# A change to a kernel

A Trainium2 kernel in Tile. Each change is traced through the code before it is run; then its result is given, and at the end why.

## The inputs

From the reference program:

~~~python
kernel_name = 'mk_adaln_d1_jaxref_r2_e56152'
_drawn_inputs = setup_inputs
def setup_inputs(seed: int=0):
    np.random.seed(seed)
    _w = jnp.asarray
    def _L0_attn_setup():
        import jax, jax.numpy as jnp
        import numpy as np
        EPS = 1e-12
        key = jax.random.key(seed)
        k1, k2 = jax.random.split(key)
        b, n, d = (4, 2048, 512)
        x = jax.random.normal(k1, (b, n, d), dtype=jnp.float32)
        W_qkva = jax.random.normal(k2, (3 * d, d), dtype=jnp.float32) * 0.02
        gamma = jnp.ones((d,), dtype=jnp.float32)
        return {'x': x, 'W_qkva': W_qkva, 'gamma': gamma}
    _L0_attn_in = _L0_attn_setup()
    def _L0_ffn_setup():
        import jax, jax.numpy as jnp
        import numpy as np
        BLOCK = 16
        _GRID = jnp.array([0.0, 0.5, 1.0, 1.5, 2.0, 3.0, 4.0, 6.0], dtype=jnp.float32)
        _MID = jnp.array([0.25, 0.75, 1.25, 1.75, 2.5, 3.5, 5.0], dtype=jnp.float32)
        def fp4_quant_dequant(x):
            shape = x.shape
            xb = x.reshape(shape[:-1] + (shape[-1] // BLOCK, BLOCK))
            scale = jnp.max(jnp.abs(xb), axis=-1, keepdims=True) / 6.0
            scale = jnp.maximum(scale, jnp.float32(1e-12))
            xn = xb / scale
            idx = jnp.searchsorted(_MID, jnp.abs(xn))
            q = _GRID[idx] * jnp.sign(xn) * scale
            return q.reshape(shape)
        def fp4_linear(x, w):
            xq = fp4_quant_dequant(x)
            wq = fp4_quant_dequant(w)
            return jnp.einsum('bsk,nk->bsn', xq, wq)
        key = jax.random.key(seed)
        k1, k2, k3, k4 = jax.random.split(key, 4)
        H, I = (512, 1408)
        x = jax.random.normal(k1, (4, 2048, H), dtype=jnp.float32)
        w_gate = jax.random.normal(k2, (I, H), dtype=jnp.float32) * 0.02
        w_up = jax.random.normal(k3, (I, H), dtype=jnp.float32) * 0.02
        w_down = jax.random.normal(k4, (H, I), dtype=jnp.float32) * 0.02
        return {'x': x, 'w_gate': w_gate, 'w_up': w_up, 'w_down': w_down}
    _L0_ffn_in = _L0_ffn_setup()
    _L0_c = _w((lambda *s: np.random.randn(*s).astype(np.float32) * 0.05)(2, 512))
    _L0_wmod = _w((lambda *s: np.random.randn(*s).astype(np.float32) * 0.05)(512, 6 * 512) * 512 ** (-0.5))
    _d = {'L0_attn_x': _L0_attn_in['x'], 'L0_attn_W_qkva': _L0_attn_in['W_qkva'], 'L0_attn_gamma': _L0_attn_in['gamma'], 'L0_ffn_w_gate': _L0_ffn_in['w_gate'], 'L0_ffn_w_up': _L0_ffn_in['w_up'], 'L0_ffn_w_down': _L0_ffn_in['w_down'], 'L0_c': _L0_c, 'L0_wmod': _L0_wmod}
    _x0 = _d['L0_attn_x']
    _d['L0_attn_x'] = jax.random.normal(jax.random.fold_in(jax.random.key(seed), 1), (2, 4096, 512), dtype=_x0.dtype)
    del _x0
    return _d
def setup_inputs(seed=0):
    import zlib
    import numpy as np
    out = dict(_drawn_inputs(seed))
    spreads = {'L0_attn_gamma': (1.0, 0.6)}
    factors = {'L0_ffn_w_gate': 2.689}
    for name, (base, spread) in spreads.items():
        noise = np.random.default_rng([zlib.crc32(name.encode()), seed]).standard_normal(out[name].shape)
        drawn = base * np.exp(spread * noise) if base else spread * noise
        out[name] = jnp.asarray(drawn.astype(out[name].dtype))
    for name, factor in factors.items():
        out[name] = (out[name] * factor).astype(out[name].dtype)
    return out
~~~

## The kernel

This version passes the check below. Parts that the changes do not touch are left out, as marked.

~~~python
from contextlib import ExitStack
import concourse.bass as bass
import concourse.tile as tile
from concourse import mybir
from concourse._compat import with_exitstack
F32 = mybir.dt.float32
F16 = mybir.dt.float16
BF16 = mybir.dt.bfloat16
U16 = mybir.dt.uint16
AF = mybir.ActivationFunctionType
ALU = mybir.AluOpType
AX = mybir.AxisListType
PSUM = bass.MemoryType.PSUM
DRAM = bass.MemoryType.DRAM
P = 128
D = 512
KC = D // P
B = 2
N = 4096
INTER = 1408
IC = INTER // P
QB = 16
NBX = D // QB
NBH = INTER // QB
TB = 512
BPB = N // TB
NBLK = B * BPB
NT = B * N // P
CHUNKS = [(0, 512), (512, 1024), (1024, 1408)]
WIDE = [(j, n1 - n0) for j, (n0, n1) in enumerate(CHUNKS)]
TIE = 1.0 + 3.0 * 2.0**-23
UNTIE = 1.0 - 3.0 * 2.0**-23
MAGIC = 2.0**22
FLOOR = 1.25 * MAGIC
WPEAK = 2.0**11
XGAIN = 2.0**8
# ... lines 37 to 49 left out
):
    nc = tc.nc
    V, A, G, T, S = nc.vector, nc.scalar, nc.gpsimd, nc.tensor, nc.sync
    const = ctx.enter_context(tc.tile_pool(name="const", bufs=1))
    work = ctx.enter_context(tc.tile_pool(name="work", bufs=2))
    small = ctx.enter_context(tc.tile_pool(name="small", bufs=3))
    dram = ctx.enter_context(tc.tile_pool(name="dram", bufs=1, space=DRAM))
    psm = ctx.enter_context(tc.tile_pool(name="psm", bufs=1, space=PSUM))
    pst = ctx.enter_context(tc.tile_pool(name="pst", bufs=2, space=PSUM))
    modd = [dram.tile([B, D], F32, name=f"modd_{s}") for s in range(6)]
    def ctile(shape, dtype, name, tag=None):
        return const.tile(shape, dtype, name=name, tag=tag or name)
    def bank(j, shape=(P, TB)):
        return psm.tile(list(shape), F32, name="mm", tag=f"mm{j}")
    def side(shape):
        return pst.tile(list(shape), F32, name="sd", tag="sd")
    mhalf = ctile([P, 4], F32, "mhalf")
    V.memset(mhalf, -0.5)
    phalf = ctile([P, 4], F32, "phalf")
# ... lines 69 to 71 left out
    def blocks(ap):
        return ap.rearrange("p (b k) -> p b k", k=QB)
    def spread(ap, nb):
        return ap.unsqueeze(2).to_broadcast([P, nb, QB])
    def flat(ap):
        return ap.rearrange("p a d -> p (a d)")
    ring = None
    def quant(src, sb, rt, nb, hl, late=False):
        inv = small.tile([P, nb], F32, name="inv", tag=f"inv{nb}", bufs=2)
        V.reciprocal(inv, sb)
        sh = small.tile([P, nb], BF16, name="sh", tag=f"sh{nb}", bufs=2)
        A.activation(sh, sb, AF.Copy, scale=rt)
        yield
        pool, w = (ring, INTER) if nb == NBH else (work, D)
        xn = pool.tile([P, w], F32, name="xn", tag=f"xn{w}", bufs=1)[:, : nb * QB]
        V.tensor_tensor(blocks(xn), blocks(src), spread(inv, nb), ALU.mult)
        sl = small.tile([P, nb], F32, name="sl", tag=f"sl{nb}", bufs=2)
# ... lines 89 to 91 left out
        she = pool.tile([P, w], BF16, name="she", tag=f"she{w}", bufs=1)[:, : nb * QB]
# ... lines 93 to 96 left out
        A.activation(a, xn, AF.Abs, scale=MAGIC)
        if late:
            A.activation(blocks(she), spread(sh, nb), AF.Copy, scale=WPEAK)
        sle = pool.tile([P, w], F16, name="sle", tag=f"sle{w}", bufs=1)[:, : nb * QB]
        A.activation(blocks(sle), spread(sl, nb), AF.Copy, scale=WPEAK)
        yield
        V.scalar_tensor_tensor(out=xn, in0=a, scalar=FLOOR, in1=xn, op0=ALU.max, op1=ALU.add)
        yield
        nq = hl[:, 0, :]
        V.scalar_tensor_tensor(out=nq, in0=a, scalar=FLOOR, in1=xn, op0=ALU.max, op1=ALU.subtract)
# ... lines 107 to 110 left out
    def run(steps):
        for _ in steps:
            pass
    def act_scales(am, nb, gain, ncol, got):
        sb = small.tile([P, nb], F32, name="sb", tag=f"sb{nb}", bufs=2)
        V.tensor_scalar(sb, am, 6e-12, TIE / 6.0, ALU.max, ALU.mult)
        rms = small.tile([P, 1], F32, name="rms", tag=f"rms{nb}")
        V.tensor_reduce(rms, sb, AX.X, ALU.max)
        rt = small.tile([P, 1], F32, name="rt", tag=f"rt{nb}")
        V.reciprocal(rt, rms)
        u = small.tile([P, ncol], F32, name="u", tag=f"u{nb}", bufs=5)
        A.activation(u, gain, AF.Copy, scale=rms)
        got += [sb, rt, u]
    def block_max(am, src):
        V.tensor_reduce(
            am, src.rearrange("p (b k) -> p b k", k=QB), AX.X, ALU.max, apply_absolute_value=True
        )
    def moments(xt):
        st = small.tile([P, 6], F32, name="st", tag="st")
        V.bn_stats(st, xt)
        return st
    def mean_rstd(st):
        mv = small.tile([P, 2], F32, name="mv", tag="mv", bufs=5)
        V.bn_aggr(mv, st)
        rstd = small.tile([P, 1], F32, name="rstd", tag="rstd", bufs=5)
        G.tensor_scalar(rstd, mv[:, 1:2], 1e-5, None, ALU.add)
        G.tensor_tensor(rstd, rstd, mhalf[:, 0:1], ALU.pow)
        return mv[:, 0:1], rstd
    def center(xt, mean, scale):
        h = load_tile()
        V.scalar_tensor_tensor(
            out=h, in0=xt, scalar=mean, in1=scale, op0=ALU.subtract, op1=ALU.mult
        )
        return h
    def shift(h, rstd, by):
        V.scalar_tensor_tensor(out=h, in0=h, scalar=rstd, in1=by, op0=ALU.mult, op1=ALU.add)
    def new_hl():
        return work.tile([P, 2, D], F16, name="hl", tag="hl", bufs=4)
    def load_tile():
        return work.tile([P, D], F32, name="ld", tag="ld", bufs=6)
    pa = ExitStack()
    apool = pa.enter_context(tc.tile_pool(name="apool", bufs=1))
    def atile(shape, dtype, name, bufs=1):
        return apool.tile(shape, dtype, name=name, tag=name, bufs=bufs)
    scratch = [ctile([P, INTER * KC], F32, f"scratch{j}", tag=f"weights{j}") for j in range(3)]
    def piece(j, n, w):
        return scratch[j][:, n * D : (n + w) * D]
    wm = {}
    for s, (j, n) in {1: (0, 0), 0: (0, KC), 2: (1, 0), 3: (1, KC), 4: (0, 0), 5: (0, KC)}.items():
        wm[s] = piece(j, n, KC).rearrange("p (k e) -> p k e", k=KC)
    wq = {divmod(n, 3): piece(2, n, 1) if n < 11 else piece(1, 2 * KC, 1) for n in range(12)}
    cT = atile([P, KC, B], F32, "cT")
    sc = atile([P, KC, B], F32, "sc")
    with nc.allow_non_contiguous_dma(reason="c is 4 KB"):
        for b in range(B):
            S.dma_start(cT[:, :, b], c[b].rearrange("(k p) -> p k", p=P))
    warm = atile([P, 4], F32, "warm")
    A.activation(warm, mhalf, AF.Sigmoid)
    A.activation(sc, cT, AF.Sigmoid)
    V.tensor_mul(sc, sc, cT)
    def load_part(e, part):
        S.dma_start(wq[e, part], w_qkva[part * D + e * P : part * D + (e + 1) * P, :])
    def load_mod(s, pieces=1):
        w = KC // pieces
        for k in range(0, KC, w):
            S.dma_start(
                wm[s][:, k : k + w, :],
                wmod[k * P : (k + w) * P, s * D : (s + 1) * D].rearrange("(k p) e -> p k e", p=P),
            )
    def mod_spread(s, b):
        pm = side((P, D))
        for k in range(KC):
            T.matmul(
                pm,
                sc[:, k, b : b + 1].to_broadcast([P, P]),
                wm[s][:, k, :],
                start=k == 0,
                stop=k == KC - 1,
            )
        return pm
    def mod_rows(s):
        pm = side((P, D))
        for k in range(KC):
            T.matmul(pm[:B, :], sc[:, k, :], wm[s][:, k, :], start=k == 0, stop=k == KC - 1)
        return s, pm[:B, :]
    def mod_columns(s):
        pm = side((P, KC, B))
        for e in range(KC):
            for k in range(KC):
                T.matmul(
                    pm[:, e, :],
                    wm[s][:, k, e * P : (e + 1) * P],
                    sc[:, k, :],
                    start=k == 0,
                    stop=k == KC - 1,
                )
        return pm
    def signed_floor(dst, src, mag):
        A.activation(mag, src, AF.Abs)
        V.tensor_scalar(dst, src, 0.0, 2.0, ALU.is_ge, ALU.mult)
        V.tensor_scalar(mag, mag, 0.25, None, ALU.max)
        V.scalar_tensor_tensor(
            out=dst, in0=dst, scalar=1.0, in1=mag, op0=ALU.subtract, op1=ALU.mult
        )
    def mod_store(s, pm, tag="row"):
        row = apool.tile([B, D], F32, name="row", tag=tag, bufs=1)
        if s == 5:
            signed_floor(row, pm, apool.tile([B, D], F32, name="mag", tag="y", bufs=3))
        else:
            A.activation(row, pm, AF.Copy, bias=1.0 if s in (1, 4) else 0.0)
        G.dma_start(modd[s], row)
    def mod_load(s, b, tag):
        t = ctile([P, D], F32, f"mod{s}_{b}", tag=tag)
        S.dma_start(t, modd[s][b : b + 1, :].to_broadcast([P, D]))
        return t
    gam = ctile([P, D], F32, "gam", tag="mod_gb")
    wqT = atile([P, 2 * KC, 3 * D], F16, "wqT")
    us = atile([P, KC, 3], F32, "us")
    rs = atile([P, KC, 3], F32, "rs")
    gq = atile([P, KC, B], F32, "gq")
    def load_qkva(e):
        for part in (2, 1, 0):
            load_part(e, part)
    def gamma_qkva(e, part, engine=G):
        engine.tensor_tensor(wq[e, part], wq[e, part], gam, ALU.mult)
    def square_qkva(e, part):
        sq = work.tile([P, D], BF16, name="sq", tag="sq", bufs=1)
        A.activation(sq, wq[e, part], AF.Square, accum_out=us[:, e, part : part + 1])
    def inverse_qkva(e, a=0, b=3):
        V.tensor_scalar(rs[:, e, a:b], us[:, e, a:b], 1e-36, 2.0**-28, ALU.max, ALU.mult)
        G.tensor_tensor(rs[:, e, a:b], rs[:, e, a:b], mhalf[:, : b - a], ALU.pow)
    def scale_qkva(e):
        inverse_qkva(e)
        gain_qkva(e)
    def gain_qkva(e):
        V.tensor_scalar(
            us[:, e, :], us[:, e, :], 1e-36, 2.0**-28 / (XGAIN * XGAIN), ALU.max, ALU.mult
        )
        G.tensor_tensor(us[:, e, :], us[:, e, :], phalf[:, :3], ALU.pow)
    whl = {}
    def hi_qkva(e, part, on_act):
        w = wq[e, part]
        hl = whl[e, part] = new_hl()
        rsc = rs[:, e, part : part + 1]
        if on_act:
            A.activation(hl[:, 0, :], w, AF.Copy, scale=rsc)
        else:
            V.tensor_scalar(hl[:, 0, :], w, rsc, None, ALU.mult)
    def lo_qkva(e, part):
        w = wq[e, part]
        hl = whl.pop((e, part))
        r = part * KC + e
        V.scalar_tensor_tensor(
            out=hl[:, 1, :],
            in0=w,
            scalar=rs[:, e, part : part + 1],
            in1=hl[:, 0, :],
            op0=ALU.mult,
            op1=ALU.subtract,
        )
        S.dma_start_transpose(wqT[:, :, r * P : (r + 1) * P], flat(hl))
    PARTS = (2, 1, 0)
    xld, xstat, xh, xrows = {}, {}, {}, {}
    def norm_load(g):
        i, t = divmod(g, KC)
        if i not in xrows:
            xrows[i] = apool.tile([P, KC, D], F32, name="xr", tag="xr", bufs=4)
        xld[g] = xrows[i][:, t, :]
        b, t0 = divmod(g * P, N)
        S.dma_start(xld[g], x[b, t0 : t0 + P, :])
    def norm_moments(g):
        xstat[g] = moments(xld[g])
    def norm_stats(g):
        xstat[g] = mean_rstd(xstat[g])
    def norm_center(g):
        xh[g] = center(xld.pop(g), xstat[g][0], ca[g * P // N])
    def norm_shift(g):
        shift(xh[g], xstat.pop(g)[1], sa[g * P // N])
    def norm_square(g):
        h = xh[g]
        sq = work.tile([P, D], BF16, name="sq", tag="sq", bufs=1)
        ss = small.tile([P, 1], F32, name="ss", tag="ss")
        A.activation(sq, h, AF.Square, accum_out=ss)
        xh[g] = h, ss
    def norm_gain(g, engine=V):
        h, ss = xh[g]
        engine.tensor_scalar(ss, ss, 1e-24, 1.0 / (D * XGAIN * XGAIN), ALU.max, ALU.mult)
        rn = small.tile([P, 1], F32, name="rn", tag="rn")
        G.tensor_tensor(rn, ss, mhalf[:, 0:1], ALU.pow)
        xh[g] = h, rn
    def norm_hi(g):
        h, rn = xh[g]
        hl = new_hl()
        A.activation(hl[:, 0, :], h, AF.Copy, scale=rn)
        xh[g] = h, rn, hl
    def norm_lo(g, xT):
        h, rn, hl = xh.pop(g)
        V.scalar_tensor_tensor(
            out=hl[:, 1, :], in0=h, scalar=rn, in1=hl[:, 0, :], op0=ALU.mult, op1=ALU.subtract
        )
        t = g % KC
        S.dma_start_transpose(xT[:, :, t * P : (t + 1) * P], flat(hl))
    def new_xT():
        return apool.tile([P, 2 * KC, TB], F16, name="xT", tag="xT", bufs=2)
    carry = [None] * KC
    PASSES = [(0, 0), (0, 1), (1, 0)]
    def mix(i, xT, e):
        ps = [bank(3 * (e % 2) + j) for j in range(3)]
        width = P if i == 0 and e == 0 else TB
        for t in range(0, TB, width):
            for pp, part in zip(ps, PARTS):
                r = part * KC + e
                n = 0
                for k in range(KC):
                    for wp, xp in PASSES:
                        T.matmul(
                            pp[:, t : t + width],
                            wqT[:, wp * KC + k, r * P : (r + 1) * P],
                            xT[:, xp * KC + k, t : t + width],
                            start=n == 0,
                            stop=n == 3 * KC - 1,
                        )
                        n += 1
        return i, e, ps
    def gates(i, e, ps):
        sig = apool.tile([P, TB], F32, name="sig", tag="sig", bufs=1)
        A.activation(sig, ps[0], AF.Sigmoid, scale=us[:, e, 2:3])
        return i, e, ps, sig
    def scan(i, e, ps, sig):
        y = apool.tile([P, TB], F32, name="y", tag="y", bufs=3)
        init = 0.0 if i % BPB == 0 else carry[e]
        V.tensor_tensor_scan(out=y, data0=sig, data1=ps[1], initial=init, op0=ALU.mult, op1=ALU.add)
        if i % BPB != BPB - 1:
            cy = small.tile([P, 1], F32, name="cy", tag="cy", bufs=8)
            A.copy(cy, y[:, TB - 1 : TB])
            carry[e] = cy
        return i, e, ps, y
    def read_out(i, e, ps, y):
        b = i // BPB
        V.scalar_tensor_tensor(
            out=y, in0=ps[2], scalar=gq[:, e, b : b + 1], in1=y, op0=ALU.mult, op1=ALU.mult
        )
        return i, e, y
    def halves(i, e, y):
        yh = apool.tile([P, 2, TB], U16, name="yh", tag="yh", bufs=1)
        A.copy(yh, y.bitcast(U16).rearrange("p (t h) -> p h t", h=2))
        yt = apool.tile([P, 2, KC, P], U16, name="yt", tag="yt", bufs=2)
        S.dma_start_transpose(
            yt.rearrange("p h t e -> p (h t) e"), yh.rearrange("p h t -> p (h t)")
        )
        return i, e, y, yt
    def joined(i, e, y, yt):
        A.copy(
            y.bitcast(U16).rearrange("p (t e h) -> p t e h", t=KC, h=2),
            yt.rearrange("p h t e -> p t e h"),
        )
        return i, e, y
    def residual(i, e, y):
        xs = xrows[i][:, :, e * P : (e + 1) * P]
        G.tensor_tensor(xs, xs, y.rearrange("p (t e) -> p t e", t=KC), ALU.add)
        b, t0 = divmod(i * TB, N)
        G.dma_start(
            out[b, t0 : t0 + TB, e * P : (e + 1) * P].rearrange("(t p) d -> p t d", p=P), xs
        )
# ... lines 375 to 379 left out
    def load_rows(w, i):
        wt = load_tile()
        S.dma_start(wt, w[i * P : (i + 1) * P, :])
        return wt
    def load_down(i, j):
        n0, n1 = CHUNKS[j]
        wt = load_tile()[:, : n1 - n0]
        S.dma_start(wt, w_down[i * P : (i + 1) * P, n0:n1])
        return wt
    def weight_max(wt, am, col, first):
        block_max(am, wt)
        V.tensor_scalar(am, am, 6e-12, TIE / 6.0, ALU.max, ALU.mult)
        if first:
            V.tensor_reduce(gsum[:, col : col + 1], am, AX.X, ALU.max)
        else:
            m = small.tile([P, 1], F32, name="gm", tag="gm")
            V.tensor_reduce(m, am, AX.X, ALU.max)
            V.tensor_tensor(gsum[:, col : col + 1], gsum[:, col : col + 1], m, ALU.max)
    gmax = dram.tile([P, 3], F32, name="gmax")
    peaks = []
    def collect_max():
        G.dma_start(gmax, gsum)
    def spread_max():
        gall = apool.tile([P, P, 3], F32, name="gall", tag="row", bufs=1)
        G.dma_start(gall, gmax.unsqueeze(0).to_broadcast([P, P, 3]))
        peaks.append(gall)
    def finish_max():
        gs = small.tile([P, 3], F32, name="gs", tag="gs", bufs=1)
        V.tensor_reduce(gs, peaks.pop().rearrange("p q c -> p c q"), AX.X, ALU.max)
        V.reciprocal(rwk, gs)
        un = UNTIE * UNTIE / (WPEAK * WPEAK)
        V.tensor_scalar(ugu, gs[:, 0:2], un, None, ALU.mult)
        V.tensor_scalar(ud, gs[:, 2:3], un, None, ALU.mult)
    wts = {}
    def weights(name, j, shape):
        if name not in wts:
            wts[name] = ctile(shape, F16, name, tag=f"weights{j}")
        return wts[name]
    def quant_rows(wt, i, am, col):
        dst = weights(("wgT", "wuT")[col], col, [P, 2 * KC, INTER])
        hl = new_hl()
        yield from quant(wt, am, rwk[:, col : col + 1], NBX, hl, late=True)
        S.dma_start_transpose(dst[:, :, i * P : (i + 1) * P], flat(hl))
    def wd_chunk(wp, k):
        j = k * P // 512
        n0, n1 = CHUNKS[j]
        return 2 * (n0 // P) + wp * ((n1 - n0) // P) + k - n0 // P
# ... lines 427 to 430 left out
        hl = new_hl().rearrange("p a d -> p (a d)")[:, : 2 * w]
# ... lines 432 to 455 left out
    def load_units(items):
        got = []
        for kind, arg in items:
            if kind in ("max", "rows"):
                got.append((kind, arg, load_rows(arg[2], arg[0])))
            elif kind in ("maxd", "down"):
                got.append((kind, arg, load_down(*arg)))
            else:
                got.append((kind, arg, None))
        return got
    def prep_gain(e):
        for part in (0, 1):
            V.tensor_tensor(
                gq[:, e, :], gq[:, e, :], us[:, e, part : part + 1].to_broadcast([P, B]), ALU.mult
            )
    qx, x1s, xst, gbs = {}, {}, {}, {}
    mods = {}
    def mods_for(b):
        if b not in mods:
            mods[b] = (mod_load(4, b, f"mod_c{b}"), mod_load(3, b, f"mod_s{b}"))
        return mods[b]
    def load_x1(i):
        x1 = load_tile()
        b, t0 = divmod(i * P, N)
        S.dma_start(x1, out[b, t0 : t0 + P, :])
        return x1
    def stats_x(x1):
        sq = work.tile([P, D], BF16, name="sq", tag="sq", bufs=1)
        nm = small.tile([P, 1], F32, name="nm", tag="nm", bufs=5)
        A.activation(sq, x1, AF.Copy, scale=-1.0 / D, accum_out=nm)
        sq = work.tile([P, D], BF16, name="sq", tag="sq", bufs=1)
        ss = small.tile([P, 1], F32, name="vs", tag="vs")
        A.activation(sq, x1, AF.Square, bias=nm, accum_out=ss)
        rstd = small.tile([P, 1], F32, name="rstd", tag="rstd", bufs=5)
        G.tensor_scalar(rstd, ss, 1.0 / D, 1e-5, ALU.mult, ALU.add)
        G.tensor_tensor(rstd, rstd, mhalf[:, 0:1], ALU.pow)
        return nm, rstd
    def quant_x(i, x1, st):
        scale, by = mods_for(i * P // N)
        nm, rstd = st
        h = x1
        V.scalar_tensor_tensor(out=h, in0=h, scalar=nm, in1=scale, op0=ALU.add, op1=ALU.mult)
# ... lines 498 to 500 left out
        am = small.tile([P, NBX], F32, name="amx", tag="amx")
        block_max(am, h)
        yield
        got = []
        act_scales(am, NBX, ugu, 2, got)
        sb, rt, u = got
        hl = new_hl()
        yield from quant(h, sb, rt, NBX, hl)
        x2T = work.tile([P, 2 * KC, P], F16, name="x2T", tag="x2T", bufs=3)
        S.dma_start_transpose(x2T, flat(hl))
        qx[i] = x2T, u
    class Unit:
        def __init__(self, kind, arg, wt):
            self.kind, self.arg, self.wt = kind, arg, wt
            self.step = 0
            if kind == "rows":
                i, col, _, ams = arg
                self.gen = quant_rows(wt, i, ams[i], col)
            elif kind == "down":
                self.gen = quant_down(wt, *arg)
        def advance(self, pos):
            if self.kind in ("rows", "down"):
                if pos == self.step:
                    next(self.gen, None)
                    self.step += 1
            elif pos == 3:
                if self.kind == "max":
                    i, col, _, ams = self.arg
                    weight_max(self.wt, ams[i], col, i == 0)
                elif self.kind == "maxd":
                    i, j = self.arg
                    weight_max(self.wt, am_d[i][j], 2, self.arg == (0, 0))
                elif self.kind == "collect":
                    collect_max()
                elif self.kind == "spread":
                    spread_max()
                else:
                    finish_max()
                self.step = 7
    ca = [ctile([P, D], F32, "ca0", tag="mod_c0"), None]
    sa = [ctile([P, D], F32, "sa0", tag="mod_s0"), None]
    def start():
        a, b_, c_ = PARTS
        def load_mod_piece(s, k):
            S.dma_start(wm[s][:, k, :], wmod[k * P : (k + 1) * P, s * D : (s + 1) * D])
        load_mod(1, KC)
        norm_load(0)
        S.dma_start(gam, gamma.partition_broadcast(P))
        for k, then in enumerate((PARTS[0], PARTS[1], PARTS[2], None)):
            if then is None:
                norm_load(1)
            else:
                load_part(0, then)
            load_mod_piece(0, k)
        norm_load(2)
        norm_load(3)
        load_qkva(1)
        norm_load(KC)
        pc = mod_spread(1, 0)
        ps = mod_spread(0, 0)
        r1 = mod_rows(1)
        r0 = mod_rows(0)
        norm_moments(0)
        norm_stats(0)
        gamma_qkva(0, a, V)
        A.activation(ca[0], pc, AF.Copy, bias=1.0)
        square_qkva(0, a)
        gamma_qkva(0, b_, V)
        square_qkva(0, b_)
        inverse_qkva(0, a, a + 1)
        norm_center(0)
        gamma_qkva(0, c_, V)
        inverse_qkva(0, b_, b_ + 1)
        hi_qkva(0, a, True)
        square_qkva(0, c_)
        lo_qkva(0, a)
        inverse_qkva(0, c_, c_ + 1)
        hi_qkva(0, b_, True)
        norm_moments(1)
        norm_stats(1)
        lo_qkva(0, b_)
        A.copy(sa[0], ps)
        norm_center(1)
        hi_qkva(0, c_, True)
        norm_shift(0)
        norm_square(0)
        lo_qkva(0, c_)
        norm_gain(0, G)
        norm_shift(1)
        norm_square(1)
        norm_hi(0)
        norm_moments(2)
        norm_moments(3)
        norm_gain(1, G)
        norm_stats(2)
        norm_hi(1)
        norm_stats(3)
        norm_lo(0, xT)
        norm_center(2)
        norm_shift(2)
        norm_square(2)
        norm_lo(1, xT)
        load_mod(2)
        norm_gain(2, G)
        norm_center(3)
        norm_shift(3)
        norm_square(3)
        norm_gain(3, G)
        norm_hi(2)
        gamma_qkva(1, a, V)
        norm_lo(2, xT)
        norm_hi(3)
        gamma_qkva(1, b_, V)
        square_qkva(1, a)
        square_qkva(1, b_)
        norm_lo(3, xT)
        load_qkva(2)
        norm_load(KC + 1)
        inverse_qkva(1, b_, a + 1)
        gamma_qkva(1, c_, V)
        mod_store(*r1, tag="yh")
        square_qkva(1, c_)
        mod_store(*r0)
        hi_qkva(1, a, False)
        inverse_qkva(1, c_, c_ + 1)
        for part in PARTS:
            gamma_qkva(2, part)
        lo_qkva(1, a)
        hi_qkva(1, b_, True)
        norm_moments(KC)
        hi_qkva(1, c_, True)
        lo_qkva(1, b_)
        norm_stats(KC)
        lo_qkva(1, c_)
        norm_load(KC + 2)
        load_qkva(3)
        norm_center(KC)
        for part in PARTS:
            square_qkva(2, part)
        norm_shift(KC)
        norm_square(KC)
        norm_gain(KC, G)
        gain_qkva(0)
        norm_moments(KC + 1)
        inverse_qkva(2)
        norm_stats(KC + 1)
        for part in PARTS:
            hi_qkva(2, part, False)
            lo_qkva(2, part)
        gain_qkva(1)
        gain_qkva(2)
    units, coming = [], []
    gate = rows = None
    joining = []
    NS = NBLK * KC
    MODS = {8: 3, 11: 4, 14: 5}
    plan = [[]] * (KC + 1) + plan
    order = tc.manual_schedule(engines={V.engine, A.engine, G.engine, S.engine, T.engine})
    with order:
        xT = new_xT()
        start()
        for slot in range(NS + 3):
            i, e = divmod(slot, KC)
            if e == 0 and slot < NS:
                if slot:
                    xT = nxT
                nxT = new_xT() if i + 1 < NBLK else None
            units, coming = coming, load_units(plan[slot]) if slot < len(plan) else []
            g = slot + KC
            if g + 3 < NT:
                norm_load(g + 3)
            cur = mix(i, xT, e) if slot < NS else None
            late = rows
            rows = None
            if slot == 0:
                cols = mod_columns(2)
            elif slot in MODS:
                rows = mod_rows(MODS[slot])
            if gate is not None:
                gate = gates(*gate)
            if len(joining) == 2 or slot >= NS + 2:
                residual(*joined(*joining.pop(0)))
            if g < NT:
                norm_hi(g)
            if gate is not None:
                gate = scan(*gate)
            if slot == 1:
                signed_floor(gq, cols, atile([P, KC, B], F32, "mag"))
                prep_gain(0)
            if g + 2 < NT:
                norm_moments(g + 2)
            if gate is not None:
                gate = read_out(*gate)
            if g < NT:
                norm_lo(g, nxT)
            if gate is not None:
                joining.append(halves(*gate))
            if slot == 1:
                for part in PARTS:
                    square_qkva(3, part)
            if g + 2 < NT:
                norm_stats(g + 2)
            for u in units:
                u.advance(1)
# ... lines 705 to 709 left out
            if g + 1 < NT:
                norm_shift(g + 1)
                norm_square(g + 1)
            if slot == 1:
                scale_qkva(3)
                for part in PARTS:
                    hi_qkva(3, part, False)
                    lo_qkva(3, part)
            for u in units:
                u.advance(4)
            coming = [Unit(*c_) for c_ in coming]
            for u in coming:
                u.advance(0)
            if g + 1 < NT:
                norm_gain(g + 1, G)
            if slot == 0:
                for part in PARTS:
                    gamma_qkva(3, part)
            for u in units:
                u.advance(5)
                u.advance(6)
            assert all(u.step == 7 for u in units)
            if 0 < slot < KC:
                prep_gain(slot)
            if slot + 2 in MODS:
                load_mod(MODS[slot + 2])
            if late is not None:
                mod_store(*late)
            if slot == KC + 1:
                ca[1] = mod_load(1, 1, "mod_c1")
                sa[1] = mod_load(0, 1, "mod_s1")
            if slot == NS // 2 + KC:
                mods_for(0)
            if slot == NS // 2 + KC + 2:
                gbs[0] = mod_load(5, 0, "mod_gb")
            if slot in (NS - 6, NS - 5):
                for n in range(2):
                    n += 2 * (slot - NS + 6)
                    x1s[n] = load_x1(n)
            if NS - 5 <= slot < NS - 1:
                n = slot - NS + 5
                xst[n] = stats_x(x1s[n])
                if n in (1, 2):
# ... lines 753 to 757 left out
    ring = ctx.enter_context(tc.tile_pool(name="ring", bufs=2))
    def products(i):
# ... lines 760 to 778 left out
        return pairs, u, ring.tile([P, INTER], F32, name="hid", tag="hid", bufs=2)
    def silu(j, pairs, u, hid):
        w = CHUNKS[j][1] - CHUNKS[j][0]
        sl = ring.tile([P, 512], F32, name="silu", tag="silu")
        A.activation(sl[:, :w], pairs[j][0][:, :w], AF.Silu, scale=u[:, 0:1])
        return sl
    def gated(j, sl, pairs, u, hid):
        n0, n1 = CHUNKS[j]
        V.scalar_tensor_tensor(
            out=hid[:, n0:n1],
            in0=pairs[j][1][:, : n1 - n0],
            scalar=u[:, 1:2],
            in1=sl[:, : n1 - n0],
            op0=ALU.mult,
            op1=ALU.mult,
        )
    def quant_h(i, hid):
        am = small.tile([P, NBH], F32, name="amh", tag="amh")
        block_max(am, hid)
        got = []
        act_scales(am, NBH, ud, 1, got)
        sb, rt, u = got
        hl = ring.tile([P, 2, INTER], F16, name="hhl", tag="hhl", bufs=2)
        yield from quant(hid, sb, rt, NBH, hl)
        hT = ring.tile([P, 2 * IC, P], F16, name="hT", tag="hT", bufs=3)
        S.dma_start_transpose(hT, flat(hl))
        qh[i] = hT, u
# ... lines 806 to 820 left out
    def finish(i, pd, u):
        b, t0 = divmod(i * P, N)
        if b not in gbs:
            t = ring.tile([P, D], F32, name="mod_gb1", tag="mod_gb1", bufs=1)
            S.dma_start(t, modd[5][b : b + 1, :].to_broadcast([P, D]))
            gbs[b] = t
        o = ring.tile([P, D], F32, name="o", tag="o", bufs=3)
        def scaled(d):
            V.scalar_tensor_tensor(
                out=o[:, d], in0=pd[:, d], scalar=u, in1=gbs[b][:, d], op0=ALU.mult, op1=ALU.mult
            )
        if i < NT - 1:
# ... lines 833 to 839 left out
            S.dma_start(out[b, t0 : t0 + P, d], o[:, d])
    LAG, LEAD = 2, 2
    qh = {}
    def step(gen, n=1):
        for _ in range(n):
            if gen is not None:
                next(gen, None)
    with tc.manual_schedule(engines={V.engine, A.engine, G.engine, S.engine, T.engine}):
        h = None
        ended = []
        for i in range(NT):
            last = i == NT - 1
            work_i = products(i)
            downs = [] if i == NT - 2 else [i - LAG - 1, i - LAG] if last else [i - LAG]
            ending, ended = ended, [down(d) for d in downs if d >= 0]
            x = None
            if i + LEAD < NT:
                x = quant_x(i + LEAD, x1s.pop(i + LEAD), xst.pop(i + LEAD))
            if i + LEAD + 2 < NT:
                x1s[i + LEAD + 2] = load_x1(i + LEAD + 2)
            step(x, 2)
            step(h)
            step(h)
            step(h, 2)
            sl = silu(0, *work_i)
            step(x)
            if i + LEAD + 1 < NT and i > 0:
                xst[i + LEAD + 1] = stats_x(x1s[i + LEAD + 1])
            step(x)
            gated(0, sl, *work_i)
            step(x)
            sl = silu(1, *work_i)
            step(x)
# ... lines 873 to 884 left out
        finish(*ended.pop(0))
        ended.append(down(NT - 1))
        for e in ended:
            finish(*e)
_TC = dict(schedule_with_timeline_sim=True)
_INS = [
# ... lines 891 to 899 left out
_OUTS = [((B, N, D), "float32")]
def kernel(**inputs):
    import numpy as _np
    import concourse.bacc as _bacc
    import concourse.tile as _tile
    from concourse import mybir as _mybir
    from concourse.bass_utils import run_bass_kernel_spmd as _run
    nc = _bacc.Bacc("TRN2", target_bir_lowering=False, num_devices=1)
    arrays, args = {}, []
    for name in _INS:
        a = _np.ascontiguousarray(inputs[name])
        arrays[f"in_{name}_dram"] = a
        args.append(
            nc.dram_tensor(
# ... lines 914 to 916 left out
    for i, (shape, dtype) in enumerate(_OUTS):
        dt = _mybir.dt.from_np(_np.dtype(dtype))
        args.append(nc.dram_tensor(f"out_{i}_dram", shape, dt, kind="ExternalOutput").ap())
    with _tile.TileContext(nc, **_TC) as tc:
        tile_adaln_block(tc, *args)
    r = _run(nc, [arrays], core_ids=[0])
    got = tuple(r.results[0][f"out_{i}_dram"] for i in range(len(_OUTS)))
    return got[0]
~~~

## The check

Each version is built for the chip and then run in the instruction-level simulator with its race detector on. The run must end, and the outputs must be finite and agree with the reference within bounds. A version can fail by a data race, a semaphore race, a deadlock, NaN or inf, wrong values, a read of memory that it has not written, or a refusal by the build. The simulator fills memory that was never written with NaN and refuses most reads of bytes that still belong to an earlier tile. Tile gives a tile its slot at its first write; tiles of one tag take their slots in the order in which the code first writes them, while other ready work may be reordered; a deadlock over slots is found when the kernel is built. The race detector takes semaphore waits and drains, with what follows from them, as order. Queue order serves between TensorE's matmuls and transposes, except in the row-tile case below; on another engine it does not order a compute instruction's write after an earlier compute instruction's read, whatever the distance. It also counts as data races, when nothing orders them, two engines on one PSUM bank and 32-partition quadrant, reads included; two matmuls from different row tiles of one tiling mode into one bank and quadrant; and two Pool instructions in which different Q7 cores both read or both write the same 16 partitions, the cores being counted from each operand's start partition. A wait on an engine's compute instruction covers its earlier compute instructions. Most reads of SBUF or PSUM bytes last written under another tensor's name are refused, padding included.

## Change 1, to the kernel above

~~~diff
--- before.py
+++ after.py
@@ -3,6 +3,7 @@
 import concourse.tile as tile
 from concourse import mybir
 from concourse._compat import with_exitstack
+from concourse.masks import make_identity
 F32 = mybir.dt.float32
 F16 = mybir.dt.float16
 BF16 = mybir.dt.bfloat16
@@ -158,9 +159,21 @@
     wm = {}
     for s, (j, n) in {1: (0, 0), 0: (0, KC), 2: (1, 0), 3: (1, KC), 4: (0, 0), 5: (0, KC)}.items():
         wm[s] = piece(j, n, KC).rearrange("p (k e) -> p k e", k=KC)
-    wq = {divmod(n, 3): piece(2, n, 1) if n < 11 else piece(1, 2 * KC, 1) for n in range(12)}
+    def group(e):
+        j, n = (2, 3 * e) if e < 3 else (1, 2 * KC)
+        return piece(j, n, 3).rearrange("p (k f) -> p k f", k=KC)
+    wq = [group(e) for e in range(KC)]
+    spare = scratch[2].bitcast(BF16)[:, 18 * D : 22 * D]
+    wsq = spare[:, : KC * 3 * P].rearrange("p (k f) -> p k f", k=KC)
+    diag = spare[:, KC * 3 * P : (KC + 1) * 3 * P].rearrange("p (a f) -> p a f", a=3)
     cT = atile([P, KC, B], F32, "cT")
     sc = atile([P, KC, B], F32, "sc")
+    gT = atile([P, KC], F32, "gT")
+    ident = atile([P, P], BF16, "ident")
+    ones = atile([P, P], BF16, "ones")
+    make_identity(nc, ident)
+    V.tensor_scalar(ident, ident, 1.0 / XGAIN, None, ALU.mult)
+    V.memset(ones, 1.0)
     with nc.allow_non_contiguous_dma(reason="c is 4 KB"):
         for b in range(B):
             S.dma_start(cT[:, :, b], c[b].rearrange("(k p) -> p k", p=P))
@@ -168,8 +181,6 @@
     A.activation(warm, mhalf, AF.Sigmoid)
     A.activation(sc, cT, AF.Sigmoid)
     V.tensor_mul(sc, sc, cT)
-    def load_part(e, part):
-        S.dma_start(wq[e, part], w_qkva[part * D + e * P : part * D + (e + 1) * P, :])
     def load_mod(s, pieces=1):
         w = KC // pieces
         for k in range(0, KC, w):
@@ -223,52 +234,54 @@
         t = ctile([P, D], F32, f"mod{s}_{b}", tag=tag)
         S.dma_start(t, modd[s][b : b + 1, :].to_broadcast([P, D]))
         return t
-    gam = ctile([P, D], F32, "gam", tag="mod_gb")
-    wqT = atile([P, 2 * KC, 3 * D], F16, "wqT")
+    wqT = [atile([P, 2, KC, 3, P], F16, f"wqT{e}") for e in range(KC)]
     us = atile([P, KC, 3], F32, "us")
-    rs = atile([P, KC, 3], F32, "rs")
+    rs = atile([P, KC, 3], BF16, "rs")
     gq = atile([P, KC, B], F32, "gq")
     def load_qkva(e):
-        for part in (2, 1, 0):
-            load_part(e, part)
-    def gamma_qkva(e, part, engine=G):
-        engine.tensor_tensor(wq[e, part], wq[e, part], gam, ALU.mult)
-    def square_qkva(e, part):
-        sq = work.tile([P, D], BF16, name="sq", tag="sq", bufs=1)
-        A.activation(sq, wq[e, part], AF.Square, accum_out=us[:, e, part : part + 1])
-    def inverse_qkva(e, a=0, b=3):
-        V.tensor_scalar(rs[:, e, a:b], us[:, e, a:b], 1e-36, 2.0**-28, ALU.max, ALU.mult)
-        G.tensor_tensor(rs[:, e, a:b], rs[:, e, a:b], mhalf[:, : b - a], ALU.pow)
-    def scale_qkva(e):
-        inverse_qkva(e)
-        gain_qkva(e)
-    def gain_qkva(e):
+        for k in range(0, KC, 2):
+            S.dma_start(wq[e][:, k : k + 2], w_qkva[e][:, k : k + 2])
+    def square_qkva(e, k):
+        A.activation(wsq[:, k, :], wq[e][:, k, :], AF.Square, scale=gT[:, k : k + 1])
+    def sum_qkva(e, ps):
+        for part in range(3):
+            for k in range(KC):
+                T.matmul(
+                    ps[:, part : part + 1],
+                    wsq[:, k, part * P : (part + 1) * P],
+                    ones[:, :1],
+                    start=k == 0,
+                    stop=k == KC - 1,
+                )
+        return ps
+    def inverse_qkva(e, ps):
         V.tensor_scalar(
-            us[:, e, :], us[:, e, :], 1e-36, 2.0**-28 / (XGAIN * XGAIN), ALU.max, ALU.mult
-        )
-        G.tensor_tensor(us[:, e, :], us[:, e, :], phalf[:, :3], ALU.pow)
-    whl = {}
-    def hi_qkva(e, part, on_act):
-        w = wq[e, part]
-        hl = whl[e, part] = new_hl()
-        rsc = rs[:, e, part : part + 1]
-        if on_act:
-            A.activation(hl[:, 0, :], w, AF.Copy, scale=rsc)
-        else:
-            V.tensor_scalar(hl[:, 0, :], w, rsc, None, ALU.mult)
-    def lo_qkva(e, part):
-        w = wq[e, part]
-        hl = whl.pop((e, part))
-        r = part * KC + e
+            us[:, e, :], ps, 1e-36, 2.0**-28 / (XGAIN * XGAIN), ALU.max, ALU.mult
+        )
+        G.tensor_tensor(rs[:, e, :], us[:, e, :], mhalf[:, :3], ALU.pow)
+        V.tensor_tensor(
+            diag,
+            ident.unsqueeze(1).to_broadcast([P, 3, P]),
+            rs[:, e, :].unsqueeze(2).to_broadcast([P, 3, P]),
+            ALU.mult,
+        )
+        V.reciprocal(us[:, e, :], rs[:, e, :])
+    def spread_qkva(e, ps):
+        T.matmul(ps, ones, diag.rearrange("p a f -> p (a f)"), start=True, stop=True)
+        return ps
+    def scale_qkva(e, k, ps):
+        w = wq[e][:, k, :]
         V.scalar_tensor_tensor(
-            out=hl[:, 1, :],
-            in0=w,
-            scalar=rs[:, e, part : part + 1],
-            in1=hl[:, 0, :],
-            op0=ALU.mult,
-            op1=ALU.subtract,
-        )
-        S.dma_start_transpose(wqT[:, :, r * P : (r + 1) * P], flat(hl))
+            out=w, in0=w, scalar=gT[:, k : k + 1], in1=ps, op0=ALU.mult, op1=ALU.mult
+        )
+    def parts_qkva(e, k):
+        return (wqT[e][:, n, k : k + 2].rearrange("p k a f -> p k (a f)") for n in range(2))
+    def hi_qkva(e, k):
+        hi, _ = parts_qkva(e, k)
+        A.copy(hi, wq[e][:, k : k + 2, :])
+    def lo_qkva(e, k):
+        hi, lo = parts_qkva(e, k)
+        V.tensor_tensor(lo, wq[e][:, k : k + 2, :], hi, ALU.subtract)
     PARTS = (2, 1, 0)
     xld, xstat, xh, xrows = {}, {}, {}, {}
     def norm_load(g):
@@ -284,8 +297,8 @@
         xstat[g] = mean_rstd(xstat[g])
     def norm_center(g):
         xh[g] = center(xld.pop(g), xstat[g][0], ca[g * P // N])
-    def norm_shift(g):
-        shift(xh[g], xstat.pop(g)[1], sa[g * P // N])
+    def norm_shift(g, by=None):
+        shift(xh[g], xstat.pop(g)[1], sa[g * P // N] if by is None else by)
     def norm_square(g):
         h = xh[g]
         sq = work.tile([P, D], BF16, name="sq", tag="sq", bufs=1)
@@ -314,24 +327,24 @@
         return apool.tile([P, 2 * KC, TB], F16, name="xT", tag="xT", bufs=2)
     carry = [None] * KC
     PASSES = [(0, 0), (0, 1), (1, 0)]
-    def mix(i, xT, e):
+    def mix(i, xT, e, got):
         ps = [bank(3 * (e % 2) + j) for j in range(3)]
+        got.append((i, e, ps))
         width = P if i == 0 and e == 0 else TB
         for t in range(0, TB, width):
             for pp, part in zip(ps, PARTS):
-                r = part * KC + e
                 n = 0
                 for k in range(KC):
                     for wp, xp in PASSES:
                         T.matmul(
                             pp[:, t : t + width],
-                            wqT[:, wp * KC + k, r * P : (r + 1) * P],
+                            wqT[e][:, wp, k, part, :],
                             xT[:, xp * KC + k, t : t + width],
                             start=n == 0,
                             stop=n == 3 * KC - 1,
                         )
                         n += 1
-        return i, e, ps
+                yield
     def gates(i, e, ps):
         sig = apool.tile([P, TB], F32, name="sig", tag="sig", bufs=1)
         A.activation(sig, ps[0], AF.Sigmoid, scale=us[:, e, 2:3])
@@ -539,116 +552,109 @@
                 self.step = 7
     ca = [ctile([P, D], F32, "ca0", tag="mod_c0"), None]
     sa = [ctile([P, D], F32, "sa0", tag="mod_s0"), None]
-    def start():
-        a, b_, c_ = PARTS
+    def start(first):
         def load_mod_piece(s, k):
             S.dma_start(wm[s][:, k, :], wmod[k * P : (k + 1) * P, s * D : (s + 1) * D])
+        S.dma_start(gT, gamma.rearrange("(k p) -> p k", p=P))
+        load_qkva(0)
+        norm_load(0)
         load_mod(1, KC)
-        norm_load(0)
-        S.dma_start(gam, gamma.partition_broadcast(P))
-        for k, then in enumerate((PARTS[0], PARTS[1], PARTS[2], None)):
-            if then is None:
-                norm_load(1)
-            else:
-                load_part(0, then)
-            load_mod_piece(0, k)
+        load_mod(0, KC)
+        norm_load(1)
         norm_load(2)
         norm_load(3)
         load_qkva(1)
-        norm_load(KC)
+        w0 = sum_qkva(0, bank(3)[:, :3])
         pc = mod_spread(1, 0)
+        b0 = spread_qkva(0, bank(4)[:, : 3 * P])
         ps = mod_spread(0, 0)
         r1 = mod_rows(1)
         r0 = mod_rows(0)
+        for k in range(KC):
+            square_qkva(0, k)
+        inverse_qkva(0, w0)
         norm_moments(0)
         norm_stats(0)
-        gamma_qkva(0, a, V)
         A.activation(ca[0], pc, AF.Copy, bias=1.0)
-        square_qkva(0, a)
-        gamma_qkva(0, b_, V)
-        square_qkva(0, b_)
-        inverse_qkva(0, a, a + 1)
+        for k in range(0, KC, 2):
+            scale_qkva(0, k, b0)
+            scale_qkva(0, k + 1, b0)
+            hi_qkva(0, k)
         norm_center(0)
-        gamma_qkva(0, c_, V)
-        inverse_qkva(0, b_, b_ + 1)
-        hi_qkva(0, a, True)
-        square_qkva(0, c_)
-        lo_qkva(0, a)
-        inverse_qkva(0, c_, c_ + 1)
-        hi_qkva(0, b_, True)
+        for k in range(0, KC, 2):
+            lo_qkva(0, k)
+        norm_shift(0, ps)
+        A.copy(sa[0], ps)
+        norm_square(0)
+        norm_gain(0, G)
         norm_moments(1)
         norm_stats(1)
-        lo_qkva(0, b_)
-        A.copy(sa[0], ps)
         norm_center(1)
-        hi_qkva(0, c_, True)
-        norm_shift(0)
-        norm_square(0)
-        lo_qkva(0, c_)
-        norm_gain(0, G)
+        norm_hi(0)
         norm_shift(1)
         norm_square(1)
-        norm_hi(0)
+        norm_gain(1, G)
         norm_moments(2)
-        norm_moments(3)
-        norm_gain(1, G)
         norm_stats(2)
+        norm_lo(0, xT)
+        load_qkva(2)
+        step(first, 3)
         norm_hi(1)
-        norm_stats(3)
-        norm_lo(0, xT)
+        for k in range(KC):
+            square_qkva(1, k)
         norm_center(2)
+        norm_lo(1, xT)
+        w1 = sum_qkva(1, bank(5)[:, :3])
+        step(first, 3)
         norm_shift(2)
         norm_square(2)
-        norm_lo(1, xT)
-        load_mod(2)
         norm_gain(2, G)
+        load_mod_piece(2, 0)
+        load_mod_piece(2, 1)
+        norm_moments(3)
+        norm_stats(3)
+        norm_hi(2)
         norm_center(3)
+        inverse_qkva(1, w1)
+        b1 = spread_qkva(1, bank(3)[:, : 3 * P])
+        norm_lo(2, xT)
+        load_mod_piece(2, 2)
+        load_mod_piece(2, 3)
+        step(first, 3)
         norm_shift(3)
         norm_square(3)
         norm_gain(3, G)
-        norm_hi(2)
-        gamma_qkva(1, a, V)
-        norm_lo(2, xT)
+        mod_store(*r1, tag="yh")
         norm_hi(3)
-        gamma_qkva(1, b_, V)
-        square_qkva(1, a)
-        square_qkva(1, b_)
+        mod_store(*r0)
+        for k in range(0, KC, 2):
+            scale_qkva(1, k, b1)
+            scale_qkva(1, k + 1, b1)
+            hi_qkva(1, k)
         norm_lo(3, xT)
-        load_qkva(2)
+        norm_load(KC)
+        load_qkva(3)
         norm_load(KC + 1)
-        inverse_qkva(1, b_, a + 1)
-        gamma_qkva(1, c_, V)
-        mod_store(*r1, tag="yh")
-        square_qkva(1, c_)
-        mod_store(*r0)
-        hi_qkva(1, a, False)
-        inverse_qkva(1, c_, c_ + 1)
-        for part in PARTS:
-            gamma_qkva(2, part)
-        lo_qkva(1, a)
-        hi_qkva(1, b_, True)
+        norm_load(KC + 2)
+        step(first, 3)
+        for k in range(KC):
+            square_qkva(2, k)
+        w2 = sum_qkva(2, side((P, 3)))
+        for k in range(0, KC, 2):
+            lo_qkva(1, k)
         norm_moments(KC)
-        hi_qkva(1, c_, True)
-        lo_qkva(1, b_)
         norm_stats(KC)
-        lo_qkva(1, c_)
-        norm_load(KC + 2)
-        load_qkva(3)
+        inverse_qkva(2, w2)
         norm_center(KC)
-        for part in PARTS:
-            square_qkva(2, part)
         norm_shift(KC)
         norm_square(KC)
         norm_gain(KC, G)
-        gain_qkva(0)
         norm_moments(KC + 1)
-        inverse_qkva(2)
         norm_stats(KC + 1)
-        for part in PARTS:
-            hi_qkva(2, part, False)
-            lo_qkva(2, part)
-        gain_qkva(1)
-        gain_qkva(2)
+    def step(gen, n=1):
+        for _ in range(n):
+            if gen is not None:
+                next(gen, None)
     units, coming = [], []
     gate = rows = None
     joining = []
@@ -658,7 +664,6 @@
     order = tc.manual_schedule(engines={V.engine, A.engine, G.engine, S.engine, T.engine})
     with order:
         xT = new_xT()
-        start()
         for slot in range(NS + 3):
             i, e = divmod(slot, KC)
             if e == 0 and slot < NS:
@@ -669,7 +674,16 @@
             g = slot + KC
             if g + 3 < NT:
                 norm_load(g + 3)
-            cur = mix(i, xT, e) if slot < NS else None
+            got = []
+            turns = mix(i, xT, e, got) if slot < NS else None
+            if slot == 0:
+                start(turns)
+            elif slot == 1:
+                spread_ps = spread_qkva(2, side((P, 3 * P)))
+                step(turns, 2)
+            else:
+                step(turns, 3)
+            cur = got[0] if slot < NS else None
             late = rows
             rows = None
             if slot == 0:
@@ -682,6 +696,11 @@
                 residual(*joined(*joining.pop(0)))
             if g < NT:
                 norm_hi(g)
+            if slot == 1:
+                for k in range(KC):
+                    square_qkva(3, k)
+                sum_ps = sum_qkva(3, side((P, 3)))
+                step(turns)
             if gate is not None:
                 gate = scan(*gate)
             if slot == 1:
@@ -695,9 +714,6 @@
                 norm_lo(g, nxT)
             if gate is not None:
                 joining.append(halves(*gate))
-            if slot == 1:
-                for part in PARTS:
-                    square_qkva(3, part)
             if g + 2 < NT:
                 norm_stats(g + 2)
             for u in units:
@@ -710,11 +726,16 @@
             if g + 1 < NT:
                 norm_shift(g + 1)
                 norm_square(g + 1)
-            if slot == 1:
-                scale_qkva(3)
-                for part in PARTS:
-                    hi_qkva(3, part, False)
-                    lo_qkva(3, part)
+            if slot in (1, 2):
+                for k in range(0, KC, 2):
+                    scale_qkva(slot + 1, k, spread_ps)
+                    scale_qkva(slot + 1, k + 1, spread_ps)
+                    hi_qkva(slot + 1, k)
+                for k in range(0, KC, 2):
+                    lo_qkva(slot + 1, k)
+                if slot == 1:
+                    inverse_qkva(3, sum_ps)
+                    spread_ps = spread_qkva(3, side((P, 3 * P)))
             for u in units:
                 u.advance(4)
             coming = [Unit(*c_) for c_ in coming]
@@ -722,9 +743,6 @@
                 u.advance(0)
             if g + 1 < NT:
                 norm_gain(g + 1, G)
-            if slot == 0:
-                for part in PARTS:
-                    gamma_qkva(3, part)
             for u in units:
                 u.advance(5)
                 u.advance(6)
@@ -840,10 +858,6 @@
             S.dma_start(out[b, t0 : t0 + P, d], o[:, d])
     LAG, LEAD = 2, 2
     qh = {}
-    def step(gen, n=1):
-        for _ in range(n):
-            if gen is not None:
-                next(gen, None)
     with tc.manual_schedule(engines={V.engine, A.engine, G.engine, S.engine, T.engine}):
         h = None
         ended = []
@@ -907,7 +921,10 @@
     nc = _bacc.Bacc("TRN2", target_bir_lowering=False, num_devices=1)
     arrays, args = {}, []
     for name in _INS:
-        a = _np.ascontiguousarray(inputs[name])
+        a = _np.asarray(inputs[name])
+        if name == "L0_attn_W_qkva":
+            a = a.reshape(3, KC, P, KC, P).transpose(1, 4, 3, 0, 2).reshape(KC, P, KC, 3 * P)
+        a = _np.ascontiguousarray(a)
         arrays[f"in_{name}_dram"] = a
         args.append(
             nc.dram_tensor(
~~~

### Trace

1. The hunks, in diff order.
   - `make_identity` is imported.
   - `wq` becomes four groups `[P, KC, 384]` F32. Groups 0–2 are `piece(2, 3e, 3)` and group 3 is `piece(1, 8, 3)`. `wsq` and `diag` are BF16 views of columns `18 * D : 22 * D` of `scratch[2]`. `gT`, `ident` and `ones` are new.
   - `load_part` goes. So do `gam`, the per-part gamma and square helpers, and the weight transposes. `wqT` becomes four tiles `[P, 2, KC, 3, P]`, and `rs` becomes BF16.
   - New helpers: `square_qkva(e, k)`, `sum_qkva`, `inverse_qkva`, `spread_qkva`, `scale_qkva`, `hi_qkva`, `lo_qkva`.
   - `norm_shift` takes an optional `by`, and `mix` becomes a generator.
   - `start(first)` is rewritten. It uses banks mm3, mm4 and mm5 and the `sd` tag.
   - Slots 0, 1 and 2 of the loop change. `step` moves up.
   - The host reorders `L0_attn_W_qkva`.

2. Host layout and load. The reshape gives axes (part, e, f, k, p), and `transpose(1, 4, 3, 0, 2)` gives (e, p, k, part, f), reshaped to `[4, 128, 4, 384]`. `w_qkva[e][:, k : k + 2]` is `[128, 2, 384]`, equal to `wq[e][:, k : k + 2]`. The contraction index p now sits on partitions, so no transpose is needed. The `_INS` and `dram_tensor` lines are partly left out. With a shape taken from the array, this agrees.

3. Space inside the scratch tiles. `scratch[2]` has 5632 F32 columns, which is 11 `D`, or 22 `D` in BF16. Groups 0–2 end at 9 `D` in F32, which is 18 `D` in BF16. `wsq` takes 4·384 = 1536 BF16 columns and `diag` takes 1536 to 1920 of the 2048 spare. Group 3 takes `8 * D : 11 * D` of `scratch[1]`, beside `wm[2]` and `wm[3]`, which end at 8 `D`. There is no overlap and nothing runs out of bounds. The only writers of the spare range are therefore `square_qkva` (for `wsq`) and `inverse_qkva` (for `diag`). No load touches it.

4. The `gT` load. `gamma.rearrange("(k p) -> p k", p=P)` has a source step of 128 elements in its last dim. It stands outside the `with nc.allow_non_contiguous_dma(...)` block that wraps the similar `cT` load. Would the build refuse it? The Trainium skill on DMA says that a strided last dim lowers to one descriptor per element. Whether the builder insists on the wrapper is not shown by any printed line, so a refusal stays possible without being established.

5. Operands. `wsq[:, k, part * P : (part + 1) * P]` as lhsT is BF16 `[128, 128]`, and `ones[:, :1]` is BF16 `[128, 1]`. The output is one PSUM F32 column. `scale_qkva` has one PSUM input, `ps`, and SBUF for the rest, so it keeps to one PSUM tensor input. `G.tensor_tensor(rs..., us..., mhalf)` is SBUF only, so the GpSimd ban on PSUM is kept. `norm_shift(0, ps)` reads one PSUM tensor on Vector. These are legal.

6. First trip of `start`, e = 0, with writers against readers in the order of the code. After the loads stand:
   - `w0 = sum_qkva(0, bank(3)[:, :3])`
   - `pc = mod_spread(1, 0)`
   - `b0 = spread_qkva(0, bank(4)[:, : 3 * P])`
   - `ps = mod_spread(0, 0)`, `r1`, `r0`
   - only then `for k in range(KC): square_qkva(0, k)` and `inverse_qkva(0, w0)`.

   `sum_qkva` is a plain function, not a generator: its twelve `T.matmul` calls are recorded when it is called. The first reads `wsq[:, 0, 0:128]`. Who has written those bytes? The first writer in the code is `A.activation(wsq[:, k, :], ...)` in `square_qkva(0, 0)`, recorded several lines later.

7. Can the scheduler turn the order round? Tile records read-after-write edges from the access history when each instruction is traced. With the matmul traced before the activation, the history holds no writer of the range. The edge drawn is write-after-read: the activation waits for the matmul. The block also stands under `tc.manual_schedule`. So the sum is held before the squares instead of after them. The matmul reads bytes that nothing has written, and the simulator has filled them with NaN. The group's results in mm3 columns 0–2 come from that fill.

8. The same inversion happens again in the same block. `spread_qkva(0, ...)` reads `diag`, while its first writer is the `V.tensor_tensor(diag, ...)` inside `inverse_qkva(0, w0)`, recorded after it. So `b0` in mm4 is also made from unwritten bytes, and `scale_qkva(0, k, b0)` would put it into all of `wq[0]`. Two independent reads of unwritten memory stand in `start`, and the `w0` one comes first on TensorE.

9. The other groups. For e = 1, `square_qkva(1, k)` stands before `sum_qkva(1, bank(5)...)`, and `inverse_qkva(1, w1)` before `spread_qkva(1, bank(3)...)`. For e = 2, the squares, sum and inverse are in `start`, and the spread is at slot 1. For e = 3, slot 1 does the squares, then the sum, then the inverse, then the spread. These three are in order, so the fault belongs to e = 0 alone.

10. Does slot allocation lock first? Tag `sd` has two slots, and the first writes run pc, ps, r1, r0, w2, cols, spread 2, sum 3, spread 3. `r1` waits for `A.activation(ca[0], pc, ...)`. `r0` waits for the reads of `ps` in `norm_shift(0, ps)` and `A.copy(sa[0], ps)`. Those wait on `b0`, which precedes `ps` on the queue, not on a later matmul. `sum_ps` at slot 1 takes the slot of `cols`, whose reader is `signed_floor(gq, cols, ...)`, printed later. That reader needs Scalar and Vector work on slot 0's banks, not a TensorE instruction behind `sum_qkva(3, ...)`. No cycle closes.

11. `mix` as a generator. At slot 0 the width is 128, so there are 4·3 = 12 yields. `start` issues `step(first, 3)` four times, after `norm_lo` 0, 1, 2 and 3, each time covering its own 128 columns. From slot 2 on, three yields match `step(turns, 3)`; slot 1 takes 2 and then 1. `got[0]` exists after the first step. The mm3 tile of slot 1's mix follows b1, whose readers are already recorded. This part is sound.

12. Weighing. The faults certain on every order are the reads of `wsq` and then `diag` for e = 0 before anything writes them. `sum_qkva(0, ...)` meets it first in the run. NaN further on would only be its consequence. The unwrapped `gT` load is a possible build refusal that would come earlier but is not established. The forecast is a failure by a read of never-written memory.

Verdict before the run: it reads memory that it has not written, or goes out of bounds (chance of passing: 4 in 100).

### Result

The version read memory that it had not written, or went out of bounds.

~~~text
RuntimeError: Attempt to read data for sbuf tensor scratch2_89 (id: 12) accessed memory that's uninitialized
~~~

## Trying a fix

Step 6 found it, and step 8 its twin. `scratch2` in the message is the tensor under `wsq` and `diag`; `sum_qkva(0, ...)` is its likely reader. Squares must precede that sum, and `inverse_qkva(0, w0)` must precede `spread_qkva(0, ...)`, both ahead of `r0`.

~~~diff
--- before.py
+++ after.py
@@ -565,13 +565,13 @@
         norm_load(3)
         load_qkva(1)
+        for k in range(KC):
+            square_qkva(0, k)
         w0 = sum_qkva(0, bank(3)[:, :3])
         pc = mod_spread(1, 0)
+        inverse_qkva(0, w0)
         b0 = spread_qkva(0, bank(4)[:, : 3 * P])
         ps = mod_spread(0, 0)
         r1 = mod_rows(1)
         r0 = mod_rows(0)
-        for k in range(KC):
-            square_qkva(0, k)
-        inverse_qkva(0, w0)
         norm_moments(0)
         norm_stats(0)
~~~

Both scratch ranges now have their writers recorded before TensorE reads them. The new waits could close a cycle over the two `sd` slots: `r0` waits for `norm_shift(0, ps)`, behind the scalings by `b0`. Since `b0` still precedes `r0` and its inverse needs only `w0`, none closes. Later groups are already in order. What remains is a fault elsewhere that the early stop hid, such as wrong values. Chance of passing: 84 in 100.

The patched version passed the check.

The run confirms the reordering: neither refusal nor deadlock is left. It was not run on a chip, and no run tested the two moves separately. The patch cures the fault and keeps the whole change. On TensorE `pc` now stands behind the squares, and `ps`, `r1` and `r0` behind the inverse.

"needs only `w0`" is too narrow: `inverse_qkva` also reads `mhalf` and `ident`, both written earlier.

## Why change 1 failed

The deciding rule, from the check, is that a read needs an earlier write; the edge follows the order in which the code's calls are traced.

Before the change, `square_qkva` squared and summed in one activation through `accum_out`, so no other engine read a scratch view between the two.

The fault is not one of the simulator alone: on a chip, by the code, the sums and the spread would take whatever those SBUF bytes held.

The trace in hindsight. Steps 6, 7 and 8 decided the case, and the order of reads and writes that they find holds. The end of step 7 is false for the run: no result in mm3 came from the NaN fill, because the simulator refused the read itself and the run stopped there.

The counts hold: twelve matmuls per sum, 1920 of 2048 spare BF16 columns, twelve yields at slot 0.

The message names the tensor but not the view, so that `wsq` was met first rests on the order on TensorE. The read of `diag` in step 8 is real by the code, but no run showed it alone.

The open doubt of step 4 is settled for the build: the failing version reached the simulator, and the patched version keeps the same `gT` load. Step 2 rested partly on left-out `_INS` lines, and the pass bears it out. The pass likewise shows no slot deadlock, as step 10 found for the failing order.

To carry over. When a change splits one computation into helpers that hand data over through shared scratch views, check for each call in program order that the helper which writes the view is called before the one which reads it. A neighbouring group in the right order does not vouch for the first.
